# A change to a kernel

A Trainium2 kernel in raw Bass. Each change is traced through the code before it is run; then its result is given, and at the end why.

## The inputs

The reference program's inputs, by name, type and shape:

~~~text
x: float32 [4, 56, 56, 128]
L0_conv_ln1_w: float32 [128]
L0_conv_ln1_b: float32 [128]
L0_conv_w_qkv: float32 [128, 384]
L0_conv_b_qkv: float32 [384]
L0_conv_rpb: float32 [4, 49]
L0_conv_w_proj: float32 [128, 128]
L0_conv_b_proj: float32 [128]
L0_conv_ln2_w: float32 [128]
L0_conv_ln2_b: float32 [128]
L0_conv_w_fc1: float32 [128, 512]
L0_conv_b_fc1: float32 [512]
L0_conv_w_fc2: float32 [512, 128]
L0_conv_b_fc2: float32 [128]
L1_attn_Wq: float32 [128, 128]
L1_attn_bq: float32 [128]
L1_attn_Wk: float32 [128, 128]
L1_attn_bk: float32 [128]
L1_attn_Wv: float32 [128, 128]
L1_attn_bv: float32 [128]
L1_ffn_sigma: float32 [16]
L1_ffn_phi: float32 [4096, 16]
L1_ffn_M_u: float32 [4, 3, 128, 128]
L1_ffn_M_phi_plus: float32 [4, 16, 128, 128]
L1_ffn_M_phi_minus: float32 [4, 16, 128, 128]
L1_ffn_log_weights: float32 [4]
L1_ffn_gumbel: float32 [4]
~~~

## The kernel

This version passes the check below. Parts that the changes do not touch are left out, as marked.

~~~python
import concourse.bass as bass
from concourse import mybir
from concourse.alu_op_type import AluOpType as ALU
from contextlib import ExitStack
import numpy as np
F32 = mybir.dt.float32
BF16 = mybir.dt.bfloat16
I32 = mybir.dt.int32
ACT = mybir.ActivationFunctionType
NB, T, C, NH, HD = 4, 3136, 128, 4, 32
G = 98
TB = 112
NJ = 7
ROWS = NB * NJ
PW = 62
EPS = 1e-5
SC = HD ** -0.5
BIG = 1.0e30
FC, NCH, SLOTS = 28, 28, 784
TERMS = [(0, 0), (0, 1), (0, 2), (1, 0), (1, 1), (1, 2), (2, 0)]
KF = 16 * len(TERMS)
KT = KF + 6
NT = 49
LEAD = 11
class Chain:
    def __init__(self, sem):
        self.sem, self.n = sem, 0
    def tick(self, ins):
        self.n += 1
        ins.then_inc(self.sem, 1)
class Carver:
    def __init__(self, buf):
        self.buf, self.at = buf, 0
    def part(self, dims, parts=128):
        n = int(np.prod(dims))
        v = self.buf[0:parts, self.at:self.at + n]
        self.at += n
        if len(dims) == 2:
            return v.rearrange("p (a b) -> p a b", a=dims[0])
        if len(dims) == 3:
            return v.rearrange("p (a b c) -> p a b c", a=dims[0], b=dims[1])
        return v
def col_of(a):
    return a.rearrange("(p o) -> p o", o=1)
def row_of(a):
    return a.rearrange("(o p) -> o p", o=1).broadcast_to([128, a.shape[0]])
def spread_steps(plan, at, *events):
    plan.setdefault(at, []).extend(events)
MIDDLE = "q_mom m_mom c_mom u_mom m_norm c_norm u_norm p_mix".split()
def order_ab():
    first, rest, fill = {}, {}, {}
    def put(at, firsts="", rests="", fills="", n=0, half=0):
        for plan, kinds in ((first, firsts), (rest, rests), (fill, fills)):
            for k in kinds.split():
                spread_steps(plan, at, (k, 2 * n + half if k[2:] in ("mom", "norm") else n))
# ... lines 56 to 58 left out
        put(q0, rests="q_mom", n=g)
        put(q0 + 1, rests="q_mom q_root", n=g, half=1)
        put(q0 + 2, rests="q_norm", n=g)
        put(q0 + 3, rests="q_norm", n=g, half=1)
        put(max(q0 + 4, LEAD + 3 + g if g < 3 else 0), rests="q_pre", n=g)
        put(q0 + 4, fills="q_turn", n=g)
        put(q0 + 5, firsts="q_xt", fills="q_qk", n=g)
        put(q0 + 6, firsts="q_keep", fills="q_value", n=g)
        put(q0 + 7, firsts="q_vadd", n=g)
        m0 = LEAD + NJ * g + 13
        put(m0, fills="m_proj", n=g)
        put(m0 + 1, firsts="m_add", rests="m_mom", n=g)
        put(m0 + 2, rests="m_mom m_root", n=g, half=1)
        put(m0 + 3, rests="m_norm", n=g)
        put(m0 + 4, rests="m_norm", n=g, half=1)
        put(m0 + 5, fills="m_turn", rests="m_mid", n=g)
        put(m0 + 6, firsts="m_xt", n=g)
        put(m0 + 7, fills="m_fc1", n=g)
        put(m0 + 8, rests="m_gelu", fills="m_fc1b", n=g)
        put(m0 + 9, firsts="m_gelub", fills="m_fc2", n=g)
        put(m0 + 10, firsts="m_add2", rests="c_mom", n=g)
        put(m0 + 11, rests="c_mom c_root", n=g, half=1)
        put(m0 + 12, rests="c_norm", n=g)
        put(m0 + 13, rests="c_norm", n=g, half=1)
        put(m0 + 14, fills="m_cov", n=g)
        put(m0 + 15, firsts="c_xt c_sum", n=g)
        a0 = LEAD + NT * b + 13 + 6 * NJ + 15
        if i == 0:
            put(a0, rests="a_ones", n=b)
            put(a0 + (b < 3), fills="a_kv", n=b)
            put(a0 + 2 + (b < 2), fills="a_sum", n=b)
        wait = 2 if b < 2 else 0
        a1 = a0 + 3 + wait + (NJ, NJ, 4, 1)[b] * i
        put(a1 - (b == 3 and i > 0), rests="a_pre", n=g)
        put(a1, fills="a_apply", n=g)
        put(a1 + 1, firsts="a_add", rests="u_mom", n=g)
        put(a1 + 2, rests="u_mom u_root", n=g, half=1)
        put(a1 + 3 + wait, rests="u_norm", n=g)
        put(a1 + 4 + wait, rests="u_norm", n=g, half=1)
        if b == 0 and i in (3, 6):
            put(a1 + 5 + wait, rests="x_again", n=i // 4)
    put(LEAD + 10, rests="p_load")
    for i, at in enumerate((7, 8, 10, 11, 12, 14)):
        put(LEAD + at, rests="z_clear", n=i)
    put(LEAD + 16, rests="p_pick")
    put(LEAD + 17, rests="p_root")
    for i in range(4):
        put(LEAD + 14 + 4 * i, rests="x_load", n=i)
        put(LEAD + 56 + 4 * i, rests="x_load", n=4 + i)
    for c in range(9):
        u = LEAD + 16 + 14 * c
        for half in range(2):
            put(u + 4 * half, rests="p_fetch", n=2 * c + half)
            for i in range(2):
                put(u + 4 * half + i + 2, rests="p_mix", n=4 * c + 2 * half + i)
        put(u + 8, rests="p_sum", n=c)
        put(u + 9, fills="p_turn", n=c)
        for i in range(3):
            put(u + 10 + 2 * i, firsts="p_cast", n=3 * c + i)
        for i in range(2):
            put(u + 11 + 2 * i, firsts="p_rest", n=2 * c + i)
    p = LEAD + NT * 3 + 1
    put(p, rests="p_phi p_vload")
    for c in range(7):
        if c < 6:
            put(p + 3 + 6 * c, rests="p_vload", n=c + 1)
        for half in range(2):
            put(p + 4 + 6 * c + half, fills="p_vdft", n=2 * c + half)
        put(p + 6 + 6 * c, firsts="p_vf", n=c)
        for i in range(3):
            put(p + 7 + 6 * c + i, rests="p_cut", n=3 * c + i)
    f = LEAD + NT * 4 + 7
    put(f - 1, rests="f_rev")
    put(f - 1, rests="f_load", n=0)
    put(f - 1, rests="f_tables")
    put(f - 1, rests="f_load", n=1)
    for at, (w, i) in enumerate(SPECTRUM_ORDER):
        u = f + 1 if at < 2 else f + 3 + at // 2 if at < 60 else f + 33 + (at - 60) // 4
        if i < 2:
            put(u, rests="" if w else "f_turn", firsts="f_turn" if w else "", n=2 * w + i)
            if i == 1:
                if w == 0:
                    put(u, rests="f_fold f_part")
                    put(u + 1, rests="f_rotate")
                if w + 2 < 6:
                    put(u, rests="f_load", n=w + 2)
        else:
            put(u, rests="f_dft", n=8 * w + i - 2)
            if w + 1 < 2 * NB:
                put(u, rests={7: "f_fold", 8: "f_part", 9: "f_rotate"}.get(i, ""), n=w + 1)
        if w % 2 and i in (5, 9):
            put(u, rests="f_store", n=w - 1 + (i == 9))
        for x in {(5, 5): (1,), (5, 9): (4, 5)}.get((w, i), ()):
            put(u, rests="w_load", n=x)
        if (w, i) in ((6, 5), (7, 5)):
            put(u, rests="t_load", n=w - 6)
        if w == 7 and i == 5:
            put(u, rests="u_load")
    for i in range(14):
        put(f + 8 + i, rests="p_store", n=i)
    put(f + 24, rests="g_load")
    put(f + 28, rests="f_load", n=6)
    for x, at in ((2, 13), (3, 16), (6, 19), (7, 22), (0, 29)):
        put(f + at, rests="w_load", n=x)
    put(f + 29, rests="f_load", n=7)
    order = [("setup", 0)]
    tiles, done = NB * NT, []
    for u in range(max(max(first), max(rest), max(fill)) + 1):
        n = u - LEAD
        order += [("setup", i) for i, at in ((1, 2), (2, 6), (3, 11)) if u == at]
        tile = lambda *stages: [(k, n - lag) for lag, k in stages
                                if 0 <= n - lag < tiles and (k != "row" or (n - lag) % NJ == NJ - 1)]
        kept = tile((5, "keep"))
        order += tile((3, "inv")) + [x for x in kept if x not in done] + tile((7, "row")) + first.get(u, [])
        order += tile((4, "turn"), (3, "snorm"), (2, "prob"), (6, "out"), (3, "v_load"), (0, "scores"))
        parts = rest.get(u, [])
        gelu = [i + 1 for i, (k, _) in enumerate(parts) if k == "m_gelu"]
        if gelu and any(k == "q_norm" for k, _ in parts):
            done = tile((4, "keep"))
            parts = parts[:gelu[0]] + done + parts[gelu[0]:]
        cut = next((i + 1 for i, (k, _) in enumerate(parts) if k in MIDDLE), 0)
        order += parts[:cut] + tile((0, "smax")) + parts[cut:] + fill.get(u, [])
    return order
EMPTIED = {"q_turn": ("xtq q_xt",), "q_qk": ("q q_keep", "k q_keep"), "q_value": ("v q_vadd",), "m_proj": ("x1 m_add",),
           "m_turn": ("xtm m_xt",), "m_fc1": ("hid m_gelu", "hid m_gelu"), "m_fc1b": ("hid m_gelub", "hid m_gelub"),
           "m_fc2": ("x2 m_add2",), "m_cov": ("csum c_sum", "xta c_xt"), "a_kv": ("kvb a_kv",), "a_sum": ("kvs a_sum",),
           "a_apply": ("t2 a_add",), "p_turn": ("rest p_rest",), "p_vdft": ("vf p_vf",)}
def bank_table(order):
    at = {event: i for i, event in enumerate(order)}
    table, banks = {}, [(-1, None)] * 4
    for k, n in order:
        for f, by in enumerate(EMPTIED.get(k, ())):
            signal, event = by.split()
            if k == "p_vdft" and n % 2:
                table[k, n, f] = (table[k, n - 1, f][0], None)
                continue
            i = min(range(4), key=lambda i: banks[i][0])
            table[k, n, f] = (i, banks[i][1])
            by, done = {"m_fc1": (n, 4 * n + f + 1), "m_fc1b": (n, 4 * n + f + 3), "p_turn": (2 * n, 2 * n + 1),
                        "p_vdft": (n // 2, n // 2 + 1)}.get(k, (n, n + 1))
            banks[i] = (at[event, by], (signal, done))
    return table
class Front:
    def __init__(self, nc, ctx, D, S, chains):
        self.D, self.S = D, S
        self.dve_steps, self.pool_steps = chains["dve"], chains["pool"]
        self.order = order_ab()
        self.banks = bank_table(self.order)
        sb = lambda name, shape, dt=F32: ctx.enter_context(nc.sbuf_tensor(name, shape, dt))
        self.psum = D["psum"]
        self.XR = sb("XR", [TB, 3 * NJ, 512])
        self.W = sb("W", [128, 8672])
        kp0, qt1, qt0, kp1 = sb("kP0", [128, PW, PW]), sb("qT1", [128, T]), sb("qT0", [128, T]), sb("kP1", [128, PW, PW])
        self.qT, self.kP = [qt0, qt1], [kp0, kp1]
        self.mx = [sb(f"mx{i}", [128, 6]) for i in range(4)]
        self.st = sb("st", [TB, 4, 6])
        self.col = sb("col", [128, 16])
        self.ident = sb("ident", [128, 128])
        z = Carver(D["zone"])
        self.XNu = [z.part([4, 128], TB) for _ in range(2)]
        self.XNc = [z.part([4, 132], TB) for _ in range(2)]
        self.XTa = [z.part([448]) for _ in range(8)]
        self.mv = [[z.part([4, 2], TB) for _ in range(2)] for _ in range(4)]
        self.rs = [[z.part([4], TB) for _ in range(2)] for _ in range(4)]
        self.nb = [z.part([4], TB) for _ in range(2)]
        self.wl1, self.rowb, self.kv = z.part([3, 128]), z.part([6, 128]), z.part([5, 128])
        self.cs = [z.part([132]) for _ in range(2)]
        self.ones, self.wpr = z.part([128]), z.part([128])
        self.rp = z.part([49], 8 * NH)
        self.half = z.part([4])
        z = Carver(D["zone"][:, 8192:16384])
        self.oT = [z.part([448]) for _ in range(3)]
        self.XNm = [z.part([4, 128], TB) for _ in range(2)]
        self.XTm = z.part([448])
        self.HT = z.part([4, 448])
        self.wqkv, self.wf1, self.wf2 = z.part([384]), z.part([512]), z.part([4, 128])
        self.biasN = z.part([2, 140])
        w = Carver(self.W)
        self.SB, self.PB = ([w.part([2, 140]) for _ in range(3)] for _ in range(2))
        self.PN = [w.part([2, 196]) for _ in range(3)]
        self.PT = [w.part([512], G) for _ in range(3)]
# ... lines 240 to 256 left out
    def row(self, g):
        return self.XR[:, g % (3 * NJ), :]
    def rows(self, g):
        return self.row(g).rearrange("j (m c) -> j m c", m=4)
    @staticmethod
    def inner(P):
        return bass.AP(P.tensor, P.offset, [list(P.ap[0]), [252, 2], [1, 140]])
    def bank(self, e, k, n, f=0):
        i, free = self.banks[k, n, f]
        if free:
            e.wait_ge(self.S[free[0]], free[1])
        return self.psum[(0, 1, 5, 7)[i]]
    def filled(self, k, n, f=0):
        return self.psum[(0, 1, 5, 7)[self.banks[k, n, f][0]]]
    def turn_rows(self, e, p, n):
        for m in range(4):
            ins = e.transpose(p[:, TB * m:TB * m + TB], n[:, m, 0:128], self.ident[0:TB, 0:TB])
        return ins
    def tensor(self, e):
        S = self.S
# ... lines 277 to 407 left out
    def load_columns(self, e):
        S, D, col = self.S, self.D, self.col
        for i, a in enumerate((D["ln1_w"], D["ln1_b"])):
            e.dma_start(col[:, i:i + 1], col_of(a)).then_inc(S["d_first"], 16)
        e.dma_start(col[:, 2:4], D["b_qkv"][0:256].rearrange("(i p) -> p i", p=128), allow_slow_non_contiguous=True).then_inc(S["d_first"], 16)
        e.dma_start(self.rowb[:, 0, :], row_of(D["b_qkv"][256:384])).then_inc(S["d_bv"], 16)
        for i, a in enumerate((D["ln2_w"], D["ln2_b"])):
            e.dma_start(col[:, 4 + i:5 + i], col_of(a)).then_inc(S["d_rest"], 16)
        e.dma_start(col[:, 6:10], D["b_fc1"].rearrange("(i p) -> p i", p=128), allow_slow_non_contiguous=True).then_inc(S["d_rest"], 16)
        for i, a in enumerate((D["b_proj"], D["b_fc2"], D["bq"], D["bk"], D["bv"])):
            e.dma_start(self.rowb[:, 1 + i, :], row_of(a)).then_inc(S["d_rest"], 16)
    def scalar(self, e):
        S, col = self.S, self.col
        for k, n in self.order:
# ... lines 422 to 518 left out
            elif k == "p_root":
                for i in range(2):
# ... lines 521 to 524 left out
                    e.activation(self.sg[:, i + 1:i + 2], self.sg[:, i:i + 1], ACT.Sqrt).then_inc(S["sqrt"], 1)
            elif k in ("f_dft", "f_part"):
                self.spec.scalar(e, k, n)
            elif k == "p_vf":
# ... lines 529 to 534 left out
    def moments(self, v, k, n):
        ch, g, ms = self.dve_steps, n // 2, (2 * (n % 2), 2 * (n % 2) + 1)
        for m in ms:
            ins = v.bn_stats(self.st[:, m, :], self.row(g)[:, 128 * m:128 * m + 128])
        ch.tick(ins)
        v.wait_ge(ch.sem, ch.n)
        for m in ms:
            ins = v.bn_aggr(self.mv[k][g % 2][:, m, :], self.st[:, m, :])
        ins.then_inc(self.S[f"var{k}"], 1)
        v.wait_ge(self.S[f"var{k}"], n + 1)
    def normed(self, v, k, n, x):
        g, ms = n // 2, (2 * (n % 2), 2 * (n % 2) + 1)
        if n % 2 == 0:
            v.wait_ge(self.S[f"rstd{k}"], g + 1)
        for m in ms:
            ins = v.tensor_scalar(x[:, m, 0:128], self.row(g)[:, 128 * m:128 * m + 128],
                                  self.mv[k][g % 2][:, m, 0:1], self.rs[k][g % 2][:, m:m + 1], ALU.subtract, ALU.mult)
        return ins
    def vector(self, v):
        S, ch = self.S, self.dve_steps
        for k, n in self.order:
# ... lines 556 to 676 left out
            elif k == "p_root":
                sg = self.sg
                for i in range(2):
# ... lines 680 to 689 left out
                    v.tensor_scalar(r, r, 0.5, None, ALU.mult).then_inc(S["root"], 1)
            elif k in ("f_turn", "f_fold", "f_rotate"):
                self.spec.vector(v, k, n)
            elif k == "p_cut":
# ... lines 694 to 707 left out
        S, ch, w, lg, tm, mk = self.S, self.dve_steps, self.D["wsel"], self.lg, self.tm, self.mk
# ... lines 709 to 739 left out
        S, w = self.S, self.D["wsel"]
# ... lines 741 to 771 left out
    def gpsimd(self, q):
        S, ch = self.S, self.pool_steps
        for k, n in self.order:
# ... lines 775 to 801 left out
            elif k == "q_pre":
                if n == 0:
                    q.wait_ge(S["d_rest"], self.n_rest)
                q.wait_ge(S["xnq"], 2 * n + 2)
                q.tensor_tensor(self.rows(n), self.rows(n), self.rowb[0:TB, 1:2, :].broadcast_to([TB, 4, 128]),
                                ALU.add).then_inc(S["addp"], 1)
            elif k == "m_mid":
                q.wait_ge(S["xnm"], 2 * n + 2)
                q.tensor_tensor(self.rows(n), self.rows(n), self.rowb[0:TB, 2:3, :].broadcast_to([TB, 4, 128]),
                                ALU.add).then_inc(S["addf"], 1)
            elif k == "z_clear":
# ... lines 813 to 824 left out
            elif k == "a_pre":
                q.wait_ge(S["xnc"], 2 * n + 2)
                q.wait_ge(S["kvw"], 2 * (n // NJ) + 2)
                q.tensor_tensor(self.rows(n), self.rows(n), self.kv[0:TB, 4:5, :].broadcast_to([TB, 4, 128]),
                                ALU.add).then_inc(S["addkv"], 1)
            elif k == "p_load":
# ... lines 831 to 833 left out
    def load_x(self, e, b, J0, J1):
        s0 = NJ * (b % 3)
        return e.dma_start(self.XR[:, s0 + J0:s0 + J1, :].rearrange("p J (m c) -> p J m c", m=4), self.D["x"][b].rearrange(
            "r w c -> (r w) c").rearrange("(J m p) c -> p J m c", J=NJ, m=4)[:, J0:J1])
    @staticmethod
    def tokens(A, g):
        b, i = g // NJ, g % NJ
        return A[b].rearrange("s (m c) -> (s m) c", m=4)[448 * i:448 * i + 448].rearrange("(m p) c -> p m c", m=4)
    def clear_rows(self, e, b, zero, done):
        for r in (0, PW - 3):
            e.dma_start(self.D["Vd"][b, r:r + 3].rearrange("r w c -> (r w c)").rearrange("(p n) -> p n", p=93),
                        zero[0:93, 0:256]).then_inc(done, 16)
    def clear_columns(self, e, b, zero, done):
        for c in (0, PW - 3):
            e.dma_start(self.D["Vd"][b, 3:PW - 3, c:c + 3, :].rearrange("r w c -> r (w c)"), zero[0:56, 0:384]
                        ).then_inc(done, 16)
    n_rest = 16 * (2 + 1 + 5 + 3 + 3)
    def setup(self, e, part):
        S, D = self.S, self.D
# ... lines 853 to 889 left out
    def sync(self, e):
        S, D = self.S, self.D
        for k, n in self.order:
# ... lines 893 to 901 left out
                                ).then_inc(S[f"d_vs{n % 2}"], 16)
            elif k == "v_load":
                b, i, x = n // NT, n // 7 % 7, n % 7
                if n == 0:
                    e.wait_ge(S["d_zero"], 16 * 4)
                if n == NT:
                    e.wait_ge(S["d_ar"], 16 * 14)
                if x == 0:
                    done = NJ * b + min(i + 1, NJ - 1) + 1
                    e.wait_ge(S["d_vs0"], 32 * ((done + 1) // 2))
                    e.wait_ge(S["d_vs1"], 32 * (done // 2))
                if n >= 4:
                    e.wait_ge(S["pv"], n - 3)
                for c in range(2):
                    e.dma_start(self.VC[n % 4][:, c, :], D["Vd"][b, 8 * i + 7 * c:8 * i + 7 * c + 7, 8 * x:8 * x + 14, :]
                                ).then_inc(S[f"d_vc{n % 4}"], 16)
            elif k == "a_add":
                e.wait_ge(S["t2"], n + 1)
                e.dma_start(self.tokens(D["T2"], n), self.rows(n)).then_inc(
                    S["d_t2a" if n < 4 else "d_t2b" if n < 7 else "d_t2" if n < 21 else "d_t2c"], 16)
            elif k == "u_norm" and n % 2:
                g = n // 2
                e.wait_ge(S["xnu"], n + 1)
                e.dma_start(self.tokens(D["Un"], g), self.XNu[g % 2]).then_inc(S[f"d_un{g % 2}"], 16)
            elif k == "x_load":
                b, i = 1 + n // 4, n % 4
                self.load_x(e, b, 2 * i, min(2 * i + 2, NJ)).then_inc(S[f"d_x{b}"], 16)
            elif k == "x_again":
                e.wait_ge(S["d_t2a" if n == 0 else "d_t2b"], 64 if n == 0 else 48)
                self.load_x(e, 3, 4 * n, 4 + 3 * n).then_inc(S[("d_x3", "d_xb")[n]], 16)
            elif k == "p_load":
                e.dma_start(self.lg[:, 0:4], row_of(D["log_w"])).then_inc(S["d_pick"], 16)
                e.dma_start(self.lg[:, 4:8], row_of(D["gumbel"])).then_inc(S["d_pick"], 16)
                e.dma_start(self.mk, D["c_msk"].rearrange("(o i) j -> o i j", o=1).broadcast_to([128, 4, 8])).then_inc(S["d_pick"], 16)
                e.wait_ge(S["pset"], 1)
                for q in range(4):
                    e.dma_start(self.sg[16 * q:16 * q + 16, 0:1], col_of(D["sigma"])).then_inc(S["d_sg"], 16)
            elif k == "p_fetch":
                c, half = n // 2, n % 2
                for i in range(4):
                    ld = 8 * c + 4 * half + i
                    if c < 8:
                        src = D[("M_pp", "M_pm")[half]][i, 2 * c:2 * c + 2]
                    else:
                        src = D["M_u"][i, 2 * half:min(3, 2 * half + 2)]
                    if ld >= 4:
                        was = ld - 4
                        e.wait_ge(S["mixed"], was + 1 + 2 * (was // 8))
                    e.dma_start(self.ML[ld % 4][:, 0:src.shape[0], :], src.rearrange("k d e -> d k e")).then_inc(S[f"d_ml{ld % 4}"], 16)
            elif k == "p_cast":
                c, i = n // 3, n % 3
                e.wait_ge(S["cast"], n + 1)
                if c < 8:
                    for par in range(2):
                        dst = D["Mbf"][par, i, 2 * c:2 * c + 2].rearrange("k (e d) -> e k d", d=128)
                        e.dma_start(dst, self.mo[i][:, 256 * par:256 * par + 256].rearrange("e (k d) -> e k d", k=2)
                                    ).then_inc(S[f"d_mo{i}"], 16)
                else:
                    for t in range(2):
                        wide = (2, 1)[t]
                        dst = D["MUd"][i, 2 * t:2 * t + wide].rearrange("k (e d) -> e k d", d=128)
                        e.dma_start(dst, self.mo[i][:, 256 * t:256 * t + 128 * wide].rearrange("e (k d) -> e k d", d=128)
                                    ).then_inc(S[f"d_mo{i}"], 16)
            elif k == "p_phi":
                e.wait_ge(S["scores"], 3 * NT)
                phv = D["phi"][0:3136].rearrange("(a j m) k -> j a m k", j=G, m=4)
                for a in range(8):
                    e.dma_start(self.ph[:, a, :].rearrange("j (m k) -> j m k", m=4), phv[:, a]).then_inc(S["d_phi"], 16)
            elif k == "p_vload":
                if n >= 2:
                    e.wait_ge(S["vmul"], 2 * n - 2)
                e.dma_start(self.vd[n % 2], D["c_vdft"][:, :, 224 * n:224 * n + 224]).then_inc(S[f"d_vd{n % 2}"], 16)
            elif k == "p_store":
                if n == 0:
                    e.wait_ge(S["vcut"], 7)
                i, t = n // 2, TERMS[n // 2][1]
                for q in (n % 2, n % 2 + 2):
                    e.dma_start(D["VbD"][q % 2, q // 2, i:KF:len(TERMS)].rearrange("k c x -> k (c x)"),
                                self.vp[t][16 * q:16 * q + 16, :]).then_inc(S["d_vb"], 16)
            elif k in ("f_rev", "f_tables", "f_load", "f_store"):
                self.spec.sync(e, k, n)
            elif k == "w_load":
                load_weights(e, self.D, self.S, n)
            elif k == "g_load":
                e.wait_ge(S["d_vb"], 16 * 28)
                e.wait_ge(S["d_ar"], 16 * 14)
                load_spectra(e, D, S, 0)
            elif k == "t_load":
                load_twiddles(e, D, S, n)
            elif k == "u_load":
                load_rows(e, D, S, 0)
FRONT_SIGNALS = ("""
    cleared kzero qbias scores lmax prob inv pn turn keep pv orow
    tq xnq xtq qmm q kmm k vmm v proj x1 addp xnm addf tm xtm fc1 hid fc2 x2 xnc cov tc
    csum kv1 kvmm kvb kv2 kvsum kvs kvw xta app addkv t2 xnu rstd0 rstd1 rstd2 rstd3 var0 var1 var2 var3
    pset pz pexp mixed mturn cast rest sqrt root vmul vf vcut d_sg
    d_rp d_xa d_xb d_x0 d_x1 d_x2 d_x3 d_first d_bv d_big d_rpb d_zero d_bias d_rest d_vs0 d_vs1 d_vc0 d_vc1 d_vc2 d_vc3
    d_t2 d_t2a d_t2b d_t2c d_un0 d_un1 d_pick d_phi d_ml0 d_ml1 d_ml2 d_ml3 d_mo0 d_mo1 d_mo2 d_vd0 d_vd1 d_vb d_ar
""").split()
SPECTRUM_PIECES = [(2, 3, 4, 0, 5, 1, 6, 7, 8, 9)] * (2 * NB)
SPECTRUM_ORDER = [(0, 0), (0, 1)] + [(w + (i < 2), i) for w in range(2 * NB) for i in SPECTRUM_PIECES[w]
                                     if w + (i < 2) < 2 * NB]
SPECTRUM_USE = {piece: i for i, piece in enumerate(SPECTRUM_ORDER)}
SPECTRUM_DONE = {(w, i): 8 * w + 1 + [j for j in SPECTRUM_PIECES[w] if j >= 2].index(i) for w in range(2 * NB) for i in range(2, 10)}
def load_weights(e, D, S, x):
    M = D["zone"][:, :].bitcast(BF16).rearrange("p (a x) -> p a x", a=2)
    n, part = x // 2, x % 2
    if x == 0:
        e.wait_ge(S["xnu"], 2 * ROWS)
    if x == 2:
        e.wait_ge(S["x2"], ROWS)
        for i in range(3):
            e.wait_ge(S[f"d_mo{i}"], 32 * 9)
    par, cs = n % 2, slice(8192 * (n // 2), 8192 * (n // 2) + 8192)
    for k in (range(4), range(4, 7))[part]:
        e.dma_start(M[k:KF:len(TERMS), par, cs], D["Mbf"][par, TERMS[k][0]][:, cs]).then_inc(S[f"d_m{n}"], 16)
    if part == 1:
        for r, tap in ((KF, par), (KF + 3, 2)):
            e.dma_start(M[r:r + 3, par, cs], D["MUd"][:, tap, cs]).then_inc(S[f"d_m{n}"], 16)
class Spectrum:
    def __init__(self, D, S, front):
        self.D, self.S, self.f, self.pool_steps = D, S, front, front.pool_steps
        XR, W = front.XR, front.W
        self.psum = D["psum"]
        x = XR[0:G, 7:21, :].rearrange("p a b -> p (a b)")
        self.F = x[:, 0:1574]
        self.Fev = self.F[:, 0:1568].rearrange("p (c h a x) -> p c h a x", c=2, h=2, a=2)
        self.spin = self.F[:, 1568:1574].rearrange("p (k a) -> p k a", a=2)
        self.fold = x[:, 1576:3624].rearrange("p (c h a x) -> p c h a x", c=2, h=2, a=2)
        self.PO, self.PE = (x[:, at:at + 1024].rearrange("p (k a x) -> p k a x", k=2, a=2) for at in (3624, 4648))
        self.U = [v.rearrange("d (s m r) -> d s m r", m=4, r=2)
                  for v in (front.kP[1].rearrange("p a b -> p (a b)")[:, 0:3136], front.qT[1][:, :])]
        w = Carver(W)
        self.UA, self.UR, self.EV, self.OD = ([w.part([4, 256], G) for _ in range(2)] for _ in range(4))
        self.rev = w.part([G], G)
    def slot(self, i):
        return self.psum[(2, 3, 4, 6)[i % 4]]
    def wait_slot(self, e, i):
        if i >= 4:
            w, r = SPECTRUM_ORDER[i - 4]
            if r < 2:
                e.wait_ge(self.S["evod"], 2 * w + r + 1)
            else:
                e.wait_ge(self.S["fu"], SPECTRUM_DONE[w, r])
    def tensor(self, e, k, n):
        S = self.S
        if k == "f_turn":
            w, a = n // 2, n % 2
            if n == 0:
                e.wait_ge(S["lmax"], NB * NT)
                e.wait_ge(S["keep"], NB * NT)
                e.wait_ge(S["orow"], ROWS)
            if a == 0:
                e.wait_ge(S[f"d_u{w % 2}"], 32 * (w // 2 + 1) + 16 * (1 - w % 2))
            self.wait_slot(e, SPECTRUM_USE[w, a])
            p = self.slot(SPECTRUM_USE[w, a])
            src = (self.UR, self.UA)[a][w % 2]
            for x in range(2):
                ins = e.matmul(p[0:G, 256 * x:256 * x + 256], self.rev[:, :], src[:, 3 - x, :], start=True, stop=True)
# ... lines 1061 to 1074 left out
                for h in range(2):
                    for a in range(2):
                        ins = e.matmul(p[:, 196 * h:196 * h + 196], self.fold[:, c, h, a, ms], self.Fev[:, c, h, a, :],
                                       start=a == 0, stop=a == 1)
            else:
                src = (self.EV, self.OD)[c][w % 2]
                for g in range(2):
                    for a in range(2):
                        ins = e.matmul(p[:, 196 * g:196 * g + 196], src[:, 2 * (g == c) + a, ms], self.Fev[:, g, 0, a, :],
                                       start=a == 0, stop=a == 1)
            ins.then_inc(S["dft"], 1)
    def scalar(self, e, k, n):
        S = self.S
        if k == "f_dft":
            w, j = n // 8, n % 8
            blk, m, c = j // 4, j // 2 % 2, j % 2
            if w % 2 == 0 and j % 4 == 0 and w >= 2:
                e.wait_ge(S[f"d_ud{blk}"], 16 * (w // 2))
            e.wait_ge(S["dft"], SPECTRUM_DONE[w, 2 + j])
            dst, src = self.U[blk][:, :, 2 * (w % 2) + m, c ^ blk], self.slot(SPECTRUM_USE[w, 2 + j])[:, 0:392]
            if blk:
                dst, src = dst.rearrange("d (l g) -> d g l", g=2), src.rearrange("d (g l) -> d g l", g=2)
            e.activation(dst, src, ACT.Copy).then_inc(S["fu"], 1)
        elif k == "f_part":
            od = self.OD[n % 2]
            if n == 0:
                e.wait_ge(S["d_once"], 16)
            e.wait_ge(S["evod"], 2 * n + 2)
            if n:
                e.wait_ge(S["rotated"], 2 * n)
            for t, src in ((self.PO, od), (self.PE, self.EV[n % 2])):
                for x in range(2):
                    for a in range(2):
                        ins = e.activation(t[:, x, a, :], src[:, 2 + a, :], ACT.Copy, scale=self.spin[:, 1 - x, a:a + 1])
                ins.then_inc(S["part"], 1)
    def vector(self, v, k, n):
        S = self.S
        if k == "f_turn":
            w, a = n // 2, n % 2
            if a == 0:
                v.wait_ge(S[f"d_u{w % 2}"], 32 * (w // 2 + 1) + 16 * (1 - w % 2))
                if w >= 2:
                    v.wait_ge(S["dft"], 8 * (w - 1))
            v.wait_ge(S["revmm"], n + 1)
            pv = self.slot(SPECTRUM_USE[w, a])[0:G, :].rearrange("p (a x) -> p a x", a=2)
            ev, od, ua, ur = (x[w % 2] for x in (self.EV, self.OD, self.UA, self.UR))
            if a == 0:
                v.tensor_tensor(ev[:, 0:2, :], ua[:, 0:2, :], pv, ALU.add)
                v.tensor_tensor(od[:, 0:2, :], ua[:, 0:2, :], pv, ALU.subtract).then_inc(S["evod"], 1)
                return
            v.tensor_tensor(ev[:, 2:4, :], ur[:, 0:2, :], pv, ALU.add)
            v.tensor_tensor(od[:, 2:4, :], pv, ur[:, 0:2, :], ALU.subtract).then_inc(S["evod"], 1)
        elif k == "f_fold":
            w, ev, od = n, self.EV[n % 2], self.OD[n % 2]
            v.wait_ge(S["evod"], 2 * w + 2)
            if w:
                v.wait_ge(S["dft"], SPECTRUM_DONE[w - 1, 5])
            v.tensor_tensor(self.fold[:, 0, 0], ev[:, 0:2, :], ev[:, 2:4, :], ALU.add)
            v.tensor_tensor(self.fold[:, 0, 1], ev[:, 0:2, :], ev[:, 2:4, :], ALU.subtract)
            v.tensor_tensor(self.fold[:, 1, 0], od[:, 0:2, :], od[:, 2:4, :], ALU.subtract)
            v.tensor_tensor(self.fold[:, 1, 1], od[:, 0:2, :], od[:, 2:4, :], ALU.add).then_inc(S["folded"], 1)
        elif k == "f_rotate":
            v.wait_ge(S["folded"], n + 1)
            for t, z, s1, op in ((self.PO, self.OD[n % 2], 1, ALU.add), (self.PE, self.EV[n % 2], 2, ALU.subtract)):
                v.wait_ge(S["part"], 2 * n + (2 if t is self.PE else 1))
                for x, s in ((1, s1), (0, 0)):
                    for a in range(2):
                        ins = v.scalar_tensor_tensor(z[:, 2 * x + a, :], z[:, a, :], self.spin[:, s, a:a + 1], t[:, x, a, :],
                                                     ALU.mult, op if s == 0 else ALU.subtract)
                ins.then_inc(S["rotated"], 1)
    def sync(self, e, k, n):
        S, D = self.S, self.D
        if k == "f_rev":
            e.wait_ge(S["d_t2"], 16 * 14)
            e.wait_ge(S["xnu"], 42)
            e.wait_ge(S["pv"], NB * NT)
            e.dma_start(self.rev[:, :], D["c_rev"]).then_inc(S["d_u0"], 16)
        elif k == "f_tables":
            e.dma_start(self.F, D["c_fwd"]).then_inc(S["d_once"], 16)
        elif k == "f_load":
            b, mp = n // 2, n % 2
            rows = lambda x: D["Un"][b, 392 * x:392 * x + 392, 256 * mp:256 * mp + 256].rearrange("(a p) x -> p a x", p=G)
            if n == 0:
                e.wait_ge(S["d_un0"], 16 * 11)
                e.wait_ge(S["d_un1"], 16 * 10)
            if n == 6:
                e.wait_ge(S["d_un0"], 16 * 14)
                e.wait_ge(S["d_un1"], 16 * 14)
            if n >= 2:
                e.wait_ge(S["evod"], 2 * (n - 2) + 2)
            e.dma_start(self.UA[n % 2], rows(0)).then_inc(S[f"d_u{n % 2}"], 16)
            e.dma_start(self.UR[n % 2], rows(1)).then_inc(S[f"d_u{n % 2}"], 16)
        elif k == "f_store":
            b, blk = n // 2, n % 2
            e.wait_ge(S["fu"], 16 * b + 8 + 4 * blk + 4)
            e.dma_start(D["Ud"][:, b, 3136 * blk:3136 * blk + 3136], self.U[blk].rearrange("d s m r -> d (s m r)")
                        ).then_inc(S[f"d_ud{blk}"], 16)
SPECTRUM_SIGNALS = "d_once d_u0 d_u1 d_ud0 d_ud1 revmm evod folded part rotated dft fu".split()
def load_spectra(e, D, S, c):
    return e.dma_start(D["V"][c % 2].rearrange("k a (h x) -> k (a h) x", h=2),
                       D["VbD"][:, :, :, 2 * c:2 * c + 2, :].rearrange("a h k c x -> k (a h) (c x)")).then_inc(S[f"d_v{c % 2}"], 16)
def load_rows(e, D, S, c):
    if c in (0, 14):
        e.wait_ge(S["d_ud0" if c == 0 else "d_ud1"], 16 * NB)
    if c >= 2:
        e.wait_ge(S["u7"], 2 if c == 2 else c + 1)
    e.dma_start(D["UL1" if c == 1 else "UL"].rearrange("d b s x -> d b (s x)"), D["Ud"][:, :, FC * 8 * c:FC * 8 * c + FC * 8]
                ).then_inc(S["d_once" if c == 1 else "d_ul"], 16)
def load_twiddles(e, D, S, c):
    return e.dma_start(D["TW"][c % 2].rearrange("p a s -> p (a s)"), row_of(D["c_tw"][c].rearrange("a s -> (a s)"))
                       ).then_inc(S[f"d_tw{c % 2}"], 16)
class Filters:
    STAGES = 2 * NCH
    def __init__(self, nc, ctx, D, S, chains):
        self.D, self.S, self.pool_steps = D, S, chains["pool"]
        sb = lambda name, shape, dt=F32: ctx.enter_context(nc.sbuf_tensor(name, shape, dt))
        self.banks = D["banks"]
        self.M = D["zone"][:, :].bitcast(BF16)[0:KT].rearrange("p (a e d) -> p a e d", a=2, e=128)
        self.Gm = sb("Gm", [128, 2, 224, 64])
        self.V, self.TW, self.UL = D["V"], D["TW"], D["UL"]
        self.U7 = [sb(f"U7{i}", [128, FC, 56]) for i in range(3)]
        self.YS = sb("YS", [128, 14, 128])
        D["UL1"] = self.YS.rearrange("p a x -> p (a x)")[:, 0:NB * FC * 8].rearrange("d (b s x) -> d b s x", b=NB, s=FC)
    @staticmethod
    def order():
        out = [("load", 0, 0), ("load", 1, 0), ("load", 2, 0)] + [("filter", 0, i) for i in range(32)]
        last = Filters.STAGES - 1
        for s in range(last + 1):
            P = s // 4
            if s % 4 == 0 and P + 1 < NCH // 2:
                out += [("v_load", P + 1, 0), ("load", 2 * P + 3, 0)]
            if s % 4 == 3 and 2 * P + 4 < NCH:
                out.append(("load", 2 * P + 4, 0))
            if s > last - 4:
                out.append(("inverse", s - last + 3, 0))
            for j in range(4):
                step = lambda k: [("filter", s + 1, 8 * j + k)] if s < last else []
                part = lambda k: [("sums", s, 7 * j + k)]
                out += step(0) + step(1) + step(2) + step(3) + part(0) + part(1) + step(4) + step(5) + part(2) + step(6)
                out += part(3) + step(7) + part(4) + part(5) + part(6)
            if s % 2:
                out.append(("store", s // 2, 0))
        return out
    def slot(self, t):
        at = 512 * (t % (8 if t < 32 else 4))
        return self.banks[:, at:at + 512].rearrange("p (e x) -> p e x", x=256)[:, :, 0:224]
    def tensor(self, e):
        S = self.S
        for k, s, i in self.order():
            P, half, par = s // 4, s // 2 % 2, s % 2
            if k == "filter":
                t = 32 * s + i
                if i == 0:
                    if s < 4:
                        e.wait_ge(S[f"d_m{s}"], 16 * 9)
                    if s % 4 == 0:
                        e.wait_ge(S[f"d_v{P % 2}"], 16 * (P // 2 + 1))
                whole = s == 0 or i % 8 < 4
                for u in ((t, t + 1) if whole and t % 2 == 0 else () if whole else (t,)):
                    if u >= 8:
                        e.wait_ge(S["gm_dve" if u % 2 else "gm_act"], (u - (4 if u >= 36 else 8)) // 2 + 1)
                pt = self.slot(t)
                if t == 2:
                    e.wait_ge(S["fu"], 8 * 2 * NB)
                for q in range(2):
                    M, V = self.M[:, par, 64 * half + 2 * i + q, :], self.V[P % 2][:, par, :]
                    if whole:
                        ins = e.matmul(pt[:, q, :], M, V, start=True, stop=True)
                    else:
                        for x in range(4):
                            ins = e.matmul(pt[32 * x:32 * x + 32, q, :], M[:, 32 * x:32 * x + 32], V,
                                           start=True, stop=True, tile_position=(0, 32 * x))
                ins.then_inc(S["gmm"], 1)
            elif k == "sums":
# ... lines 1249 to 1254 left out
                if s % 4 == 0 and i in (0, 14):
                    e.wait_ge(S["u7"], 2 * P + ch + 2 if s or i else 1)
                if s == 0 and i == 6:
                    e.wait_ge(S["u7"], 2)
# ... lines 1259 to 1267 left out
    def evict_filter(self, e, s, i):
        t = 32 * s + i
        e.wait_ge(self.S["gmm"], t + 1)
        if s == 1 and i < 2:
            e.wait_ge(self.S["d_ud1"], 64)
        if s >= 2 and i < 2:
            e.wait_ge(self.S["sums"], 28 * (s - 1))
        return self.Gm[:, s % 2, :, 2 * i:2 * i + 2], self.slot(t).rearrange("d e x -> d x e")
    def scalar(self, e):
        S = self.S
# ... lines 1278 to 1288 left out
    def vector(self, v):
        S = self.S
        for k, s, i in self.order():
            if k == "filter" and i % 2:
                dst, src = self.evict_filter(v, s, i)
                v.tensor_copy(dst, src).then_inc(S["gm_dve"], 1)
    def gpsimd(self, q):
        S, D = self.S, self.D
# ... lines 1297 to 1309 left out
        S, ch = self.S, self.pool_steps
# ... lines 1311 to 1336 left out
    def sync(self, e):
        S, D = self.S, self.D
        for k, c, _ in self.order():
            if k == "v_load":
                if c >= 2:
                    e.wait_ge(S["gmm"], 128 * (c - 1))
                load_spectra(e, D, S, c)
            elif k == "load":
                if c >= 2:
                    e.wait_ge(S["u7"], c)
                    load_twiddles(e, D, S, c)
                if c:
                    load_rows(e, D, S, c)
            elif k == "store":
                e.wait_ge(S["ys"], 4 * c + 4)
                P, half = c // 2, c % 2
                for x in range(4):
                    e.dma_start(D["Yd"][56 * P:56 * P + 56].rearrange("(g s) r h x -> s r g h x", s=4)[x, :, :, half, :],
                                self.YS[32 * x:32 * x + 32, :, :]).then_inc(S["d_y"], 16)
            elif k == "inverse":
                e.wait_ge(S["gmm"], 32 * (Filters.STAGES - 3 + c))
                if c < 2:
                    e.dma_start(D["IV"][c], D["c_inv"][:, c]).then_inc(S["d_iv"], 16)
                elif c == 2:
                    e.wait_ge(S["d_y"], 64 * (NCH // 2))
                    for a in range(4):
                        load_y(e, D, D["YL0"], a, 0, 0).then_inc(S["d_ylh"], 16)
                else:
                    e.wait_ge(S["d_y"], 64 * (NCH - 2))
                    for a in range(4, 7):
                        load_y(e, D, D["YL0"], a, 0, 0).then_inc(S["d_yl0"], 16)
                    e.wait_ge(S["sums"], 28 * (Filters.STAGES - 1))
                    e.dma_start(D["rev"], D["c_rev"]).then_inc(S["d_rev"], 16)
                    for a in range(7):
                        load_y(e, D, D["YL1"], a, 0, 1).then_inc(S["d_yl1"], 16)
        e.wait_ge(S["d_ylh"], 64)
        e.wait_ge(S["d_y"], 64 * NCH)
        load_y(e, D, D["YL0"], 7, 0, 0).then_inc(S["d_ylh"], 16)
        load_y(e, D, D["YL1"], 7, 0, 1).then_inc(S["d_yl1"], 16)
        e.wait_ge(S["sums"], 28 * Filters.STAGES)
        load_out(e, D, S, 0)
FILTER_SIGNALS = "gmm gm_act gm_dve u7 sums ys d_m0 d_m1 d_m2 d_m3 d_v0 d_v1 d_tw0 d_tw1 d_ul d_y d_ylh d_yl0 d_yl1 d_iv d_rev".split()
def load_y(e, D, yl, a, b, pp):
    src = D["Yd"][G * a:G * a + G].rearrange("s (p r b) h x -> s b p r (h x)", r=2, b=4)[:, b, 2 * pp:2 * pp + 2]
    return e.dma_start(yl[a // 4][:, 1024 * (a % 4):1024 * (a % 4) + 1024].rearrange("s (p r x) -> s p r x", p=2, r=2), src)
def out_rows(A, n, k):
    b, pp = n // 2, n % 2
    return A[b, 392 * k:392 * k + 392, 256 * pp:256 * pp + 256].rearrange("(a p) x -> p a x", p=G)
def load_out(e, D, S, n):
    for k in range(2):
        e.dma_start(D["RN"][n % 2][:, k], out_rows(D["T2"], n, k)).then_inc(S[f"d_rn{n % 2}"], 16)
INVERSE_USES = [("two", 0), ("four", 0), ("two", 1), ("four", 1), ("odd", 0), ("mirror", 0), ("odd", 1), ("mirror", 1), ("turn", 0)]
# ... lines 1389 to 1391 left out
INVERSE_DONE = {use: i + 1 for i, use in enumerate([use for use in INVERSE_USES if use[0] != "turn"])}
INVERSE_GROUPS = {"two": (2, 4), "four": (0, 2), "odd": (4, 8), "mirror": (4, 8)}
class Inverse:
    def __init__(self, nc, ctx, D, S, chains):
        self.D, self.S, self.steps = D, S, chains["dve"]
        sb = lambda name, shape, dt=F32: ctx.enter_context(nc.sbuf_tensor(name, shape, dt))
# ... lines 1398 to 1411 left out
    def bank(self, kind, t):
        return self.psum[INVERSE_USES.index((kind, t)) % 8][0:G, :]
    def wait_bank(self, e, kind, t):
        i = INVERSE_USES.index((kind, t)) - 8
        if i >= 0:
            k, u = INVERSE_USES[i]
            name, n = {"two": ("half", u + 1), "four": ("gh", u + 1), "odd": ("rows", 2 * u + 1), "mirror": ("rows", 2 * u + 2),
                       "turn": ("turned", 2 * u + 2)}[k]
            e.wait_ge(self.S[name], n)
    def sums(self, e, kind, t, a0, a1):
        n, q = t // 2, t % 2
        p, x = self.bank(kind, t), G * q + (196 if kind == "mirror" else 0)
        lo, hi = INVERSE_GROUPS[kind]
        cut = kind in ("odd", "mirror") and t < 2
        for c in range(2):
            for a in range(a0, a1):
                k = (a >= 4) ^ c
                ins = e.matmul(p[:, 256 * c:256 * c + 256], self.D["IV"][c][:, a, x:x + G], self.YC[n % 2][:, int(k), a],
                               start=a == lo and (c == 0 or not cut), stop=a == hi - 1 and (c == 1 or not cut))
        return ins
    def turn(self, e, t):
        self.wait_bank(e, "turn", t)
        e.wait_ge(self.S["tdif"], t + 1)
        e.matmul(self.bank("turn", t), self.D["rev"], self.DF.rearrange("p a x -> p (a x)"), start=True, stop=True
                 ).then_inc(self.S["tmm"], 1)
    def tensor(self, e):
        S = self.S
# ... lines 1439 to 1469 left out
    def scalar(self, e):
        S = self.S
        for t in range(16):
            e.wait_ge(S["idft"], INVERSE_DONE["two", t])
            if t >= 2:
                e.wait_ge(S["gh"], t - 1)
            e.activation(self.PB[t % 2][:, :], self.bank("two", t), ACT.Copy).then_inc(S["half"], 1)
    def combine(self, v, n, h, k, a0=0, a1=4):
        S = self.S
# ... lines 1479 to 1498 left out
    def vector(self, v):
        S, w, ch = self.S, self.D["wsel"], self.steps
# ... lines 1501 to 1506 left out
        for t in range(17):
# ... lines 1508 to 1522 left out
            if t < 16:
# ... lines 1524 to 1528 left out
                v.wait_ge(ch.sem, ch.n)
                v.tensor_tensor(sc[:, 0], self.bank("odd", t), self.GH[:, 0, :], ALU.add).then_inc(S["rows"], 1)
                v.wait_ge(S["idft"], INVERSE_DONE["mirror", t])
                v.wait_ge(S["gh"], t + 1)
                v.tensor_tensor(sc[:, 1], self.bank("mirror", t), self.GH[:, 1, :], ALU.add).then_inc(S["rows"], 1)
                v.wait_ge(S["rows"], 2 * t + 2)
                v.tensor_tensor(self.DF[:, :, :], self.SC[:, :, 0, :], self.SC[:, :, 1, :], ALU.subtract).then_inc(S["tdif"], 1)
                ch.tick(v.tensor_tensor(self.NT[:, :, :], self.SC[:, :, 0, :], self.SC[:, :, 1, :], ALU.add))
# ... lines 1537 to 1550 left out
    def sync(self, e):
        S, D = self.S, self.D
        for n in range(8):
            if n + 2 < 8:
                e.wait_ge(S["yc"], 2 * n + 3)
                for a in range(8):
                    load_y(e, D, self.YL[n % 2], a, (n + 2) // 2, n % 2).then_inc(S[f"d_yl{n % 2}"], 16)
            if n + 1 < 8:
                if n >= 1:
                    e.wait_ge(S[f"d_o{(n + 1) % 2}"], 32 * ((n - 1) // 2 + 1))
                load_out(e, D, S, n + 1)
            for name, count, rows in ((("turned", 4 * n + 4, slice(0, 4)),) if n < 7 else
                                      (("turned", 30, slice(0, 4, 3)), ("kept", 32, slice(1, 2)), ("turned", 32, slice(2, 3)))):
                e.wait_ge(S["kept"], 4 * n + 4 if n < 7 else 30)
                e.wait_ge(S[name], count)
                for k in range(2):
                    e.dma_start(out_rows(self.out, n, k)[:, rows], self.RN[n % 2][:, k, rows]).then_inc(S[f"d_o{n % 2}"], 16)
        e.wait_ge(S["d_o0"], 32 * 4)
        e.wait_ge(S["d_o1"], 32 * 3 + 96)
INVERSE_SIGNALS = "yc idft half gh rows tdif tmm turned kept d_rn0 d_rn1 d_o0 d_o1".split()
def program(nc, x, ln1_w, ln1_b, w_qkv, b_qkv, rpb, w_proj, b_proj, ln2_w, ln2_b, w_fc1, b_fc1, w_fc2, b_fc2,
            Wq, bq, Wk, bk, Wv, bv, sigma, phi, M_u, M_pp, M_pm, log_w, gumbel,
            c_id, c_fwd, c_vdft, c_tw, c_inv, c_ar, c_msk, c_rev, out):
    with ExitStack() as ctx:
        names = FRONT_SIGNALS + SPECTRUM_SIGNALS + FILTER_SIGNALS + INVERSE_SIGNALS
        S = {n: ctx.enter_context(nc.semaphore(n)) for n in names}
        chains = {n: Chain(ctx.enter_context(nc.semaphore(f"chain_{n}"))) for n in ("dve", "pool")}
        dr = lambda name, shape, dt=F32: nc.dram_tensor(name, shape, dt, kind="Internal").ap()
        banks = ctx.enter_context(nc.psum_tensor("banks", [128, 8 * 512], F32))
        zone = ctx.enter_context(nc.sbuf_tensor("zone", [128, 16384], F32))
        D = dict(x=x, ln1_w=ln1_w, ln1_b=ln1_b, w_qkv=w_qkv, b_qkv=b_qkv, rpb=rpb, w_proj=w_proj, b_proj=b_proj,
# ... lines 1582 to 1589 left out
                 wsel=ctx.enter_context(nc.sbuf_tensor("wsel", [128, 24], F32)),
                 IV=[zone[0:G, at:at + 3136].rearrange("p (a x) -> p a x", a=8) for at in (0, 8192)],
                 YL0=[zone[0:G, 4096:8192], zone[0:G, 12288:16384]], banks=banks)
        D["V"] = [ctx.enter_context(nc.sbuf_tensor(f"V{i}", [KT, 2, 224], BF16)) for i in range(2)]
        D["TW"] = [ctx.enter_context(nc.sbuf_tensor(f"TW{i}", [128, 3, FC], F32)) for i in range(2)]
        D["UL"] = ctx.enter_context(nc.sbuf_tensor("UL", [128, NB, FC, 8], F32))
# ... lines 1596 to 1619 left out
def tables():
    NP_, J = 1568, 784
# ... lines 1622 to 1640 left out
    V = np.empty((784, 784, 2))
# ... lines 1642 to 1662 left out
def shape_constants():
    fwd, vdft, tw, inv = tables()
    ar = np.zeros((2, 6, NCH, 2, FC, 2), np.float32)
    ar[:, 0:3, :, 0, :, 0] = 1
    ar[:, 0:3, 0, 0, 0, 1] = 1
    ar[0, 3:6, :, 1, :, 0] = 1
    ar[0, 3:6, 0, 1, 0, 1] = 1
    msk = np.array([[1.0 if J < 8 >> i else 0.0 for J in range(8)] for i in range(4)], np.float32)
    return {"c_id": np.eye(128, dtype=np.float32), "c_fwd": fwd, "c_vdft": vdft, "c_tw": tw, "c_inv": inv,
            "c_ar": ar.reshape(2, 6, NCH, 2, 56).transpose(0, 3, 1, 2, 4), "c_msk": msk, "c_rev": np.eye(G, dtype=np.float32)[::-1]}
_INS = ['x', 'L0_conv_ln1_w', 'L0_conv_ln1_b', 'L0_conv_w_qkv', 'L0_conv_b_qkv', 'L0_conv_rpb', 'L0_conv_w_proj', 'L0_conv_b_proj', 'L0_conv_ln2_w', 'L0_conv_ln2_b', 'L0_conv_w_fc1', 'L0_conv_b_fc1', 'L0_conv_w_fc2', 'L0_conv_b_fc2', 'L1_attn_Wq', 'L1_attn_bq', 'L1_attn_Wk', 'L1_attn_bk', 'L1_attn_Wv', 'L1_attn_bv', 'L1_ffn_sigma', 'L1_ffn_phi', 'L1_ffn_M_u', 'L1_ffn_M_phi_plus', 'L1_ffn_M_phi_minus', 'L1_ffn_log_weights', 'L1_ffn_gumbel']
def kernel(**inputs):
# ... lines 1675 to 1681 left out
    for name, a in [(n, inputs[n]) for n in _INS] + list(consts.items()):
        a = _np.ascontiguousarray(a)
        arrays[f"in_{name}_dram"] = a
        args.append(nc.dram_tensor(f"in_{name}_dram", a.shape, _mybir.dt.from_np(a.dtype), kind="ExternalInput").ap())
    args.append(nc.dram_tensor("out_0_dram", (4, 56, 56, 128), _mybir.dt.float32, kind="ExternalOutput").ap())
# ... lines 1687 to 1690 left out
~~~

## The check

Each version is built for the chip and then run in the instruction-level simulator with its race detector on. The run must end, and the outputs must be finite and agree with the reference within bounds. A version can fail by a data race, a semaphore race, a deadlock, NaN or inf, wrong values, a read of memory that it has not written, or a refusal by the build. The simulator fills memory that was never written with NaN and refuses most reads of bytes that still belong to an earlier tile.

## Change 1, to the kernel above

~~~diff
--- before.py
+++ after.py
@@ -138,14 +138,15 @@
             put(u, rests="" if w else "f_turn", firsts="f_turn" if w else "", n=2 * w + i)
             if i == 1:
                 if w == 0:
-                    put(u, rests="f_fold f_part")
-                    put(u + 1, rests="f_rotate")
+                    put(u, rests="f_fold")
                 if w + 2 < 6:
                     put(u, rests="f_load", n=w + 2)
         else:
             put(u, rests="f_dft", n=8 * w + i - 2)
             if w + 1 < 2 * NB:
                 put(u, rests={7: "f_fold", 8: "f_part", 9: "f_rotate"}.get(i, ""), n=w + 1)
+            if w == 0:
+                put(u, rests={3: "f_part", 5: "f_rotate"}.get(i, ""))
         if w % 2 and i in (5, 9):
             put(u, rests="f_store", n=w - 1 + (i == 9))
         for x in {(5, 5): (1,), (5, 9): (4, 5)}.get((w, i), ()):
@@ -157,6 +158,8 @@
     for i in range(14):
         put(f + 8 + i, rests="p_store", n=i)
     put(f + 24, rests="g_load")
+    put(f + 25, rests="f_early", n=6)
+    put(f + 27, rests="f_early", n=7)
     put(f + 28, rests="f_load", n=6)
     for x, at in ((2, 13), (3, 16), (6, 19), (7, 22), (0, 29)):
         put(f + at, rests="w_load", n=x)
@@ -1151,19 +1154,21 @@
             e.dma_start(self.rev[:, :], D["c_rev"]).then_inc(S["d_u0"], 16)
         elif k == "f_tables":
             e.dma_start(self.F, D["c_fwd"]).then_inc(S["d_once"], 16)
-        elif k == "f_load":
+        elif k in ("f_load", "f_early"):
             b, mp = n // 2, n % 2
             rows = lambda x: D["Un"][b, 392 * x:392 * x + 392, 256 * mp:256 * mp + 256].rearrange("(a p) x -> p a x", p=G)
             if n == 0:
                 e.wait_ge(S["d_un0"], 16 * 11)
                 e.wait_ge(S["d_un1"], 16 * 10)
             if n == 6:
-                e.wait_ge(S["d_un0"], 16 * 14)
-                e.wait_ge(S["d_un1"], 16 * 14)
+                e.wait_ge(S["d_un0"], 16 * (13 if k == "f_early" else 14))
+                e.wait_ge(S["d_un1"], 16 * (12 if k == "f_early" else 14))
             if n >= 2:
                 e.wait_ge(S["evod"], 2 * (n - 2) + 2)
-            e.dma_start(self.UA[n % 2], rows(0)).then_inc(S[f"d_u{n % 2}"], 16)
-            e.dma_start(self.UR[n % 2], rows(1)).then_inc(S[f"d_u{n % 2}"], 16)
+            if n < 6 or k == "f_early":
+                e.dma_start(self.UA[n % 2], rows(0)).then_inc(S[f"d_u{n % 2}"], 16)
+            if k == "f_load":
+                e.dma_start(self.UR[n % 2], rows(1)).then_inc(S[f"d_u{n % 2}"], 16)
         elif k == "f_store":
             b, blk = n // 2, n % 2
             e.wait_ge(S["fu"], 16 * b + 8 + 4 * blk + 4)
~~~

### Trace

**Step 1. The diff in order.**
- Hunk 1a: `f_part` n=0 and `f_rotate` n=0 leave the (0,1) unit, and only `f_fold` n=0 stays. Buffers involved include PO, PE, EV[0], OD[0]; semaphores are `d_once`, `evod`, `part`, `rotated`, `folded`.
- Hunk 1b: at w == 0, `f_part` is put at piece i=3 and `f_rotate` at i=5, both n=0.
- Hunk 2: new events `("f_early", 6)` at f+25 and `("f_early", 7)` at f+27.
- Hunk 3: `Spectrum.sync` accepts `f_early`. For n = 6, 7 the UA load moves to `f_early` and the UR load stays in `f_load`. The n=6 waits on `d_un0`/`d_un1` become 13/12 for `f_early`. `d_u0` and `d_u1` are incremented.

**Step 2. Units of the moved steps.** SPECTRUM_ORDER starts (0,0),(0,1),(0,2),(0,3),(0,4),(1,0),(0,5),(1,1),(0,6),(0,7),(0,8),(0,9). With `f + 3 + at // 2`: (0,2),(0,3) fall at f+4, (0,4),(1,0) at f+5, (0,5),(1,1) at f+6, (0,6),(0,7) at f+7, (0,8),(0,9) at f+8. So `f_part` 0 sits at f+4 behind `f_dft` 1, and `f_rotate` 0 at f+6.

**Step 3. Can the later `f_part` 0 stall the scalar queue?** Ahead of it, `f_dft` 0 and 1 wait `dft` 1 and 2. The matmuls for blk 0 read `self.fold`, which `f_fold` 0 still fills at f+1 behind both f_turns. Slot uses 2 and 3 are below 4, so `wait_slot` adds nothing. `f_part` itself waits `d_once` 16 (f_tables at f-1) and `evod` 2, both from earlier units. The tensor's own waits for f_dft lie in the left-out lines 1061 to 1074.

**Step 4. Does `f_rotate` 0 come too late, or corrupt a reader?** Vector at f+6 runs `f_turn` 3 as a first, waiting `revmm` 4. The tensor's f_turn 3 is use 7 and needs use 3, (0,3): `fu` ≥ 2, given by scalar at f+4. Then rotate waits `folded` 1, `part` 1 and 2, all produced earlier. It overwrites EV[0]/OD[0], while pieces 2 to 5 read only `fold`. Pieces 6 to 9 start at f+7. `f_part` 1 at f+8 waits `rotated` 2, which rotate 0 gives at f+6. `f_turn` 4, the next writer of EV[0], waits `dft` 8. No cycle and no unordered access arises from this move.

**Step 5. Do the new `d_un` counts cover UA's rows?** `tokens` gives 112 rows of s per group. `rows(0)` for b=3 is s 0:392, so groups 21 to 24. Even groups through 24: 0, 2, ..., 24 are 13; odd through 23 are 12. This equals the new `13`/`12`. Group 24's store is at a1 + 4 with a0 = 11+147+13+42+15 = 228 and a1 = 231+3 = 234, so unit 238. With f = 11+196+7 = 214, that is f+24, one unit before f+25. Group 25's store at f+25 may be in flight on `d_un1`; what keeps it behind group 23's completion is the vector's u_norm wait, in left-out lines. The counts are adequate on that condition.

**Step 6. Would UA[0] be free?** `evod` ≥ 10 for n=6 means f_turn (4,1) finished. (4,1) is at 37, unit f+21. For n=7, `evod` ≥ 12 means (5,1), at 47, unit f+26, ahead of f+27. Both waits are reachable, if the code is executed.

**Step 7. Is the code for `f_early` executed?** The only caller of `Spectrum.sync` in print is in `Front.sync`:
`elif k in ("f_rev", "f_tables", "f_load", "f_store"): self.spec.sync(e, k, n)`.
The diff has three hunks, at 138, 157 and 1151, and none touches this line. For the event `("f_early", 6)` the tuple does not contain the name. The branches after it are `w_load`, `g_load`, `t_load`, `u_load`, and no branch matches. Lines 893 to 901 are left out, but they are unchanged from a version in which no `f_early` event existed. The scalar dispatch sends only `("f_dft", "f_part")` to the spectrum, and the vector's only `("f_turn", "f_fold", "f_rotate")`. The event is therefore silently skipped, and the extended `k in ("f_load", "f_early")` inside `Spectrum.sync` is reached only with `f_load`.

**Step 8. What `f_load` now does for n=6 and 7.** `if n < 6 or k == "f_early"` is false for (f_load, 6), so there is no UA transfer. `if k == "f_load"` is true: UR[0] is loaded and gives +16 on `d_u0`. The same holds for n=7 with `d_u1`.

**Step 9. Semaphore totals.**
- `d_u0`: rev gives 16. n=0, 2, 4 give 32 each, reaching 112. n=6 gives 16. Final value 128.
- Wait at w=6, a=0 on tensor and vector: `32 * (w // 2 + 1) + 16 * (1 - w % 2)` = 32·4 + 16 = 144.
- `d_u1`: n=1, 3, 5 give 96, n=7 gives 16, total 112; the wait at w=7 is 32·4 = 128.

Middle trip w=4: 32·3 + 16 = 112 against 112, which passes. First trip w=0: 48 against 16+32, which passes. At w=6, 128 never reaches 144. No other printed line increments `d_u0`; its increments come from `f_rev` and the load branch.

**Step 10. Consequence along the queues.** The tensor queue stops before the f_turn matmul for w=6, at 57, unit f+31. Vector stops at its own `d_u0` ≥ 144. `evod` stays at 12, so the folds and DFTs of w=6 never run, and `fu` stays below the 8·2·NB = 64 that the filter stage waits for. Sync's later `f_store` for b=3 waits `fu` ≥ 60 and stops too. Nothing reads the stale UA first, because the wait precedes both the matmul and the tensor_tensor.

**Step 11. Other refusals or earlier faults.** `bank_table` looks up `EMPTIED.get(k, ())`, so an unknown kind passes through without a KeyError. The smax and keep insertions end near unit 210, before f, so the reordered rest lists leave them alone. No new operand shape appears.

**Step 12. Weighing.** The moved part and rotate steps look ordered. The certain fault is the unrouted `f_early`: two UA loads are never issued, and the w=6 wait for 144 on `d_u0` cannot be met on any schedule. The forecast is a hang of tensor and vector at that wait, before any wrong data could be produced.

Verdict before the run: it deadlocks (chance of passing: 3 in 100).

### Result

The version deadlocked.

~~~text
DeadlockException: Deadlock detected!
simulate(): machine quiescent with 10 timeline(s) still parked — deadlock:
  Core 0: DVE is stuck at I-14571 (EventSemaphore, just before kernel.py:1125): d_u0 (Sem209) is 128 and must be >= 144. Everything found on this core that adds to it has run; SP I-17265 (DMACopy, kernel.py:1171) is the last in program order.
  Core 0: PE is stuck at I-7497 (EventSemaphore, just before kernel.py:1063): d_u0 (Sem209) is 128 and must be >= 144. Everything found on this core that adds to it has run; SP I-17265 (DMACopy, kernel.py:1171) is the last in program order.
  Core 0: SP is stuck at I-17274 (DMACopy, kernel.py:1175): fu (Sem219) is 42 and must be >= 44. ACT I-10122 (Activation, kernel.py:1100) would add 1, but ACT is stuck at it; 21 more instructions would add to it.
  Core 0: ACT is stuck at I-10122 (Activation, kernel.py:1100): dft (Sem218) is 42 and must be >= 43. PE I-7504 (Matmult, kernel.py:1080) would add 1, but comes 6 instructions after I-7497, where PE is stuck; 21 more instructions would add to it.
  Core 0: PL is stuck at I-38517 (EventSemaphore, just before kernel.py:1322): d_ul (Sem234) is 0 and must be >= 16. SP I-17296 
~~~

## Trying a fix

Step 7 found it: `Front.sync` never dispatches `f_early`. The 128 against 144 on `d_u0` for DVE and PE is step 9's one missing `UA` load. The repair must route the event; the `fu`, `dft` and cut-off `d_ul` waits are consequences.

~~~diff
--- before.py
+++ after.py
@@ -982,5 +982,5 @@
                     e.dma_start(D["VbD"][q % 2, q // 2, i:KF:len(TERMS)].rearrange("k c x -> k (c x)"),
                                 self.vp[t][16 * q:16 * q + 16, :]).then_inc(S["d_vb"], 16)
-            elif k in ("f_rev", "f_tables", "f_load", "f_store"):
+            elif k in ("f_rev", "f_tables", "f_load", "f_early", "f_store"):
                 self.spec.sync(e, k, n)
             elif k == "w_load":
~~~

With both early loads issued, `d_u0` reaches 112 + 32 = 144 and `d_u1` 96 + 32 = 128. `evod` 10 and 12 free the `UA` buffers, and neither wait needs a later SP step. The new risk is the count of 12 on `d_un1` with group 25's store already issued: it is safe if that store was ordered behind group 23's completion, likely by the left-out `u_norm` wait. The moved part and rotate steps ran without complaint. Chance of passing: 90 in 100.

The patched version passed the check.

The run confirms that routing `f_early` ends the deadlock and that the outputs agree in the check; the patched version was not run on a chip. The patch cures the fault, takes back no part of the change and adds no wait beyond those that the change wrote into the `f_early` handler. The forecast guessed at the left-out `u_norm` wait for the count of 12 on `d_un1`. The check raised no complaint there, but no run tested that count, or the moved steps, alone.

## Why change 1 failed

The code gives the rule: an event in the order does work only in a queue whose branches take its kind, and any other kind is skipped without an error. The message adds that a wait above the sum of all increments never passes. Before the change, the kind `f_load`, which the dispatch tuple already named, issued both loads of each pair itself. A chip would hang in the same way (not run).

The trace in hindsight. The forecast of the trace was right; steps 7 to 9 decided it. Step 1 has one false detail: before the change only `f_part` 0 stood in the (0,1) unit, f+1, while `f_rotate` 0 was put at `u + 1`, f+2. Step 10 has two false details. "at 57, unit f+31": (6,0) is at 55, unit f+30, while 57 is (6,1). "Sync's later `f_store` for b=3 waits `fu` ≥ 60 and stops too": SP stops earlier, at b=2, block 0, where 32 + 8 + 4 = 44. Step 10 also missed that the last six DFTs of w=5 are held up: `f_turn` is among the firsts of its unit, ahead of that unit's `f_dft`. Steps 3 to 5 leaned on left-out tensor and vector lines. The patched version keeps the moved `f_part` and `f_rotate` and the 13/12 counts, which settles those doubts for the check only.

To carry over. When a change adds an event kind to a schedule and a handler for it, follow the name through each engine's dispatch branches, then sum the semaphore's increments against its last wait.
